# Layer-2 layernorm inverse square root moved from VectorE to GpSimd, with re-timed side work in the attention schedule

A Trainium2 kernel in raw Bass, reviewed for correctness before it was run.

## The reference

~~~python
import numpy as np
import jax
import jax.numpy as jnp
def _softmax(x, axis=-1):
    return jax.nn.softmax(x, axis=axis)
def _gelu(x):
    return jax.nn.gelu(x, approximate=True)
def _silu(x):
    return jax.nn.silu(x)
def _sigmoid(x):
    return jax.nn.sigmoid(x)
def _layernorm(x, axis=-1, eps=1e-05):
    m = jnp.mean(x, axis=axis, keepdims=True)
    v = jnp.var(x, axis=axis, keepdims=True)
    return (x - m) / jnp.sqrt(v + eps)
def _scatter_add(tgt, idx, src, axis=0):
    return tgt.at[idx].add(src)
def _segment_sum(src, seg, n):
    return jax.ops.segment_sum(src, seg, n)
kernel_name = 'mk_prb_d2_jaxref_r8_cee307'
def setup_inputs(seed: int=0):
    np.random.seed(seed)
    _w = jnp.asarray
    def _L0_attn_setup():
        import jax, jax.numpy as jnp
        import numpy as np
        DIM = 128
        N_HEADS = 16
        HEAD_DIM = DIM // N_HEADS
        D_LATENT = 32
        B, T = (1, 512)
        key = jax.random.key(seed)
        ks = jax.random.split(key, 6)
        s = 0.02
        return {'x': jax.random.normal(ks[0], (B, T, DIM), dtype=jnp.float32), 'W_DKV': jax.random.normal(ks[1], (DIM, D_LATENT), dtype=jnp.float32) * s, 'W_UK': jax.random.normal(ks[2], (D_LATENT, DIM), dtype=jnp.float32) * s, 'W_UV': jax.random.normal(ks[3], (D_LATENT, DIM), dtype=jnp.float32) * s, 'W_UQ': jax.random.normal(ks[4], (DIM, DIM), dtype=jnp.float32) * s, 'W_O': jax.random.normal(ks[5], (DIM, DIM), dtype=jnp.float32) * s}
    _L0_attn_in = _L0_attn_setup()
    def _L0_ffn_setup():
        import jax, jax.numpy as jnp
        import numpy as np
        BLOCK = 16
        _GRID = jnp.array([0.0, 0.5, 1.0, 1.5, 2.0, 3.0, 4.0, 6.0], dtype=jnp.float32)
        _MID = jnp.array([0.25, 0.75, 1.25, 1.75, 2.5, 3.5, 5.0], dtype=jnp.float32)
        def fp4_quant_dequant(x):
            shape = x.shape
            xb = x.reshape(shape[:-1] + (shape[-1] // BLOCK, BLOCK))
            scale = jnp.max(jnp.abs(xb), axis=-1, keepdims=True) / 6.0
            scale = jnp.maximum(scale, jnp.float32(1e-12))
            xn = xb / scale
            idx = jnp.searchsorted(_MID, jnp.abs(xn))
            q = _GRID[idx] * jnp.sign(xn) * scale
            return q.reshape(shape)
        def fp4_linear(x, w):
            xq = fp4_quant_dequant(x)
            wq = fp4_quant_dequant(w)
            return jnp.einsum('bsk,nk->bsn', xq, wq)
        key = jax.random.key(seed)
        k1, k2, k3, k4 = jax.random.split(key, 4)
        H, I = (128, 352)
        x = jax.random.normal(k1, (4, 512, H), dtype=jnp.float32)
        w_gate = jax.random.normal(k2, (I, H), dtype=jnp.float32) * 0.02
        w_up = jax.random.normal(k3, (I, H), dtype=jnp.float32) * 0.02
        w_down = jax.random.normal(k4, (H, I), dtype=jnp.float32) * 0.02
        return {'x': x, 'w_gate': w_gate, 'w_up': w_up, 'w_down': w_down}
    _L0_ffn_in = _L0_ffn_setup()
    def _L1_attn_setup():
        import jax, jax.numpy as jnp
        import numpy as np
        D_MODEL = 128
        NHEAD = 16
        HEAD_DIM = D_MODEL // NHEAD
        SCALE = float(np.sqrt(HEAD_DIM))
        key = jax.random.key(seed)
        ks = jax.random.split(key, 6)
        B, T = (2, 256)
        x = jax.random.normal(ks[0], (B, T, D_MODEL), dtype=jnp.float32)
        s = 1.0 / np.sqrt(D_MODEL)
        qkv_w = jax.random.uniform(ks[1], (3 * D_MODEL, D_MODEL), jnp.float32, -s, s)
        qkv_b = jax.random.uniform(ks[2], (3 * D_MODEL,), jnp.float32, -s, s)
        out_w = jax.random.uniform(ks[3], (D_MODEL, D_MODEL), jnp.float32, -s, s)
        out_b = jax.random.uniform(ks[4], (D_MODEL,), jnp.float32, -s, s)
        decay_alpha = jnp.full((NHEAD,), 0.1, dtype=jnp.float32)
        return {'x': x, 'qkv_w': qkv_w, 'qkv_b': qkv_b, 'out_w': out_w, 'out_b': out_b, 'decay_alpha': decay_alpha}
    _L1_attn_in = _L1_attn_setup()
    def _L1_ffn_setup():
        import jax, jax.numpy as jnp
        import numpy as np
        E, D, H = (32, 128, 128)
        TOP_K = 2
        key = jax.random.key(seed)
        k0, k1, k2, k3 = jax.random.split(key, 4)
        x = jax.random.normal(k0, (2, 256, D), dtype=jnp.float32)
        Wg = jax.random.normal(k1, (D, E), dtype=jnp.float32) * 0.02
        W1 = jax.random.normal(k2, (E, D, H), dtype=jnp.float32) * 0.02
        b1 = jnp.zeros((E, H), dtype=jnp.float32)
        W2 = jax.random.normal(k3, (E, H, D), dtype=jnp.float32) * 0.02
        b2 = jnp.zeros((E, D), dtype=jnp.float32)
        return {'x': x, 'Wg': Wg, 'W1': W1, 'b1': b1, 'W2': W2, 'b2': b2}
    _L1_ffn_in = _L1_ffn_setup()
    _d = {'L0_attn_x': _L0_attn_in['x'], 'L0_attn_W_DKV': _L0_attn_in['W_DKV'], 'L0_attn_W_UK': _L0_attn_in['W_UK'], 'L0_attn_W_UV': _L0_attn_in['W_UV'], 'L0_attn_W_UQ': _L0_attn_in['W_UQ'], 'L0_attn_W_O': _L0_attn_in['W_O'], 'L0_ffn_w_gate': _L0_ffn_in['w_gate'], 'L0_ffn_w_up': _L0_ffn_in['w_up'], 'L0_ffn_w_down': _L0_ffn_in['w_down'], 'L1_attn_qkv_w': _L1_attn_in['qkv_w'], 'L1_attn_qkv_b': _L1_attn_in['qkv_b'], 'L1_attn_out_w': _L1_attn_in['out_w'], 'L1_attn_out_b': _L1_attn_in['out_b'], 'L1_attn_decay_alpha': _L1_attn_in['decay_alpha'], 'L1_ffn_Wg': _L1_ffn_in['Wg'], 'L1_ffn_W1': _L1_ffn_in['W1'], 'L1_ffn_b1': _L1_ffn_in['b1'], 'L1_ffn_W2': _L1_ffn_in['W2'], 'L1_ffn_b2': _L1_ffn_in['b2']}
    _x0 = _d['L0_attn_x']
    _d['L0_attn_x'] = jax.random.normal(jax.random.fold_in(jax.random.key(seed), 1), (8, 512, 128), dtype=_x0.dtype)
    del _x0
    return _d
def reference(L0_attn_x, L0_attn_W_DKV, L0_attn_W_UK, L0_attn_W_UV, L0_attn_W_UQ, L0_attn_W_O, L0_ffn_w_gate, L0_ffn_w_up, L0_ffn_w_down, L1_attn_qkv_w, L1_attn_qkv_b, L1_attn_out_w, L1_attn_out_b, L1_attn_decay_alpha, L1_ffn_Wg, L1_ffn_W1, L1_ffn_b1, L1_ffn_W2, L1_ffn_b2):
    def _L0_attn_ref(x, W_DKV, W_UK, W_UV, W_UQ, W_O):
        import jax, jax.numpy as jnp
        import numpy as np
        DIM = 128
        N_HEADS = 16
        HEAD_DIM = DIM // N_HEADS
        D_LATENT = 32
        B, T = (1, 512)
        b, t, d = x.shape
        h, hd = (N_HEADS, HEAD_DIM)
        c_kv = x @ W_DKV
        k = (c_kv @ W_UK).reshape(b, t, h, hd)
        v = (c_kv @ W_UV).reshape(b, t, h, hd)
        q = (x @ W_UQ).reshape(b, t, h, hd)
        scale = 1.0 / jnp.sqrt(jnp.asarray(hd, x.dtype))
        scores = jnp.einsum('bqhd,bkhd->bhqk', q, k) * scale
        causal = jnp.tril(jnp.ones((t, t), dtype=bool))
        scores = jnp.where(causal, scores, jnp.asarray(-jnp.inf, scores.dtype))
        probs = jax.nn.softmax(scores, axis=-1)
        ctx = jnp.einsum('bhqk,bkhd->bqhd', probs, v).reshape(b, t, d)
        return ctx @ W_O
    def _L0_ffn_ref(x, w_gate, w_up, w_down):
        import jax, jax.numpy as jnp
        import numpy as np
        BLOCK = 16
        _GRID = jnp.array([0.0, 0.5, 1.0, 1.5, 2.0, 3.0, 4.0, 6.0], dtype=jnp.float32)
        _MID = jnp.array([0.25, 0.75, 1.25, 1.75, 2.5, 3.5, 5.0], dtype=jnp.float32)
        def fp4_quant_dequant(x):
            shape = x.shape
            xb = x.reshape(shape[:-1] + (shape[-1] // BLOCK, BLOCK))
            scale = jnp.max(jnp.abs(xb), axis=-1, keepdims=True) / 6.0
            scale = jnp.maximum(scale, jnp.float32(1e-12))
            xn = xb / scale
            idx = jnp.searchsorted(_MID, jnp.abs(xn))
            q = _GRID[idx] * jnp.sign(xn) * scale
            return q.reshape(shape)
        def fp4_linear(x, w):
            xq = fp4_quant_dequant(x)
            wq = fp4_quant_dequant(w)
            return jnp.einsum('bsk,nk->bsn', xq, wq)
        gate = fp4_linear(x, w_gate)
        y = fp4_linear(x, w_up)
        h = jax.nn.silu(gate) * y
        return fp4_linear(h, w_down)
    def _L1_attn_ref(x, qkv_w, qkv_b, out_w, out_b, decay_alpha):
        import jax, jax.numpy as jnp
        import numpy as np
        D_MODEL = 128
        NHEAD = 16
        HEAD_DIM = D_MODEL // NHEAD
        SCALE = float(np.sqrt(HEAD_DIM))
        B, T, D = x.shape
        qkv = x @ qkv_w.T + qkv_b
        qkv = qkv.reshape(B, T, 3, NHEAD, HEAD_DIM).transpose(2, 0, 3, 1, 4)
        q, k, v = (qkv[0], qkv[1], qkv[2])
        logits = jnp.einsum('bhqd,bhkd->bhqk', q, k) / SCALE
        pos = jnp.arange(T, dtype=jnp.float32)
        dist = jnp.abs(pos[None, :] - pos[:, None])
        alpha = jax.nn.softplus(decay_alpha)
        logits = logits - alpha[:, None, None] * dist[None]
        attn = jax.nn.softmax(logits, axis=-1)
        out = jnp.einsum('bhqk,bhkd->bhqd', attn, v)
        out = out.transpose(0, 2, 1, 3).reshape(B, T, D)
        out = out @ out_w.T + out_b
        return out
    def _L1_ffn_ref(x, Wg, W1, b1, W2, b2):
        import jax, jax.numpy as jnp
        import numpy as np
        E, D, H = (32, 128, 128)
        TOP_K = 2
        orig_shape = x.shape
        xf = x.reshape(-1, x.shape[-1])
        scores = jax.nn.softmax(xf @ Wg, axis=-1)
        top_w, top_idx = jax.lax.top_k(scores, TOP_K)
        top_w = jax.nn.softmax(top_w, axis=-1)
        combine = jnp.sum(jax.nn.one_hot(top_idx, E, dtype=xf.dtype) * top_w[..., None], axis=1)
        hdn = jax.nn.gelu(jnp.einsum('td,edh->eth', xf, W1) + b1[:, None, :], approximate=False)
        y_e = jnp.einsum('eth,ehd->etd', hdn, W2) + b2[:, None, :]
        y = jnp.einsum('etd,te->td', y_e, combine)
        return y.reshape(orig_shape)
    x = L0_attn_x
    xn = _layernorm(x, axis=-1)
    x = x + _L0_attn_ref(xn, L0_attn_W_DKV, L0_attn_W_UK, L0_attn_W_UV, L0_attn_W_UQ, L0_attn_W_O) + _L0_ffn_ref(xn, L0_ffn_w_gate, L0_ffn_w_up, L0_ffn_w_down)
    xn = _layernorm(x, axis=-1)
    x = x + _L1_attn_ref(xn, L1_attn_qkv_w, L1_attn_qkv_b, L1_attn_out_w, L1_attn_out_b, L1_attn_decay_alpha) + _L1_ffn_ref(xn, L1_ffn_Wg, L1_ffn_W1, L1_ffn_b1, L1_ffn_W2, L1_ffn_b2)
    return x
_drawn_inputs = setup_inputs
def setup_inputs(seed=0):
    import zlib
    import numpy as np
    out = dict(_drawn_inputs(seed))
    spreads = {'L1_attn_decay_alpha': (0.10000000149011612, 0.6),
     'L1_ffn_b1': (0.0, 0.8),
     'L1_ffn_b2': (0.0, 0.1)}
    factors = {'L0_attn_W_DKV': 8.0,
     'L0_attn_W_UK': 8.0,
     'L0_attn_W_UV': 8.0,
     'L0_attn_W_UQ': 8.0,
     'L0_attn_W_O': 8.0,
     'L0_ffn_w_gate': 4.307,
     'L0_ffn_w_up': 4.183,
     'L0_ffn_w_down': 4.118,
     'L1_ffn_W1': 3.053,
     'L1_ffn_W2': 2.758,
     'L1_attn_qkv_b': 3.832}
    for name, (base, spread) in spreads.items():
        noise = np.random.default_rng([zlib.crc32(name.encode()), seed]).standard_normal(out[name].shape)
        drawn = base * np.exp(spread * noise) if base else spread * noise
        out[name] = jnp.asarray(drawn.astype(out[name].dtype))
    for name, factor in factors.items():
        out[name] = (out[name] * factor).astype(out[name].dtype)
    return out
~~~

## The kernel before

This version passed the check below.

Parts that the change does not touch are left out, as marked.

~~~python
from contextlib import ExitStack
import numpy as np
import concourse.bass as bass
from concourse import mybir
F32 = mybir.dt.float32
BF16 = mybir.dt.bfloat16
I32 = mybir.dt.int32
ALU = mybir.AluOpType
ACT = mybir.ActivationFunctionType
AX = mybir.AxisListType.X
P = 128
D = 128
SEQS = 8
T = 512
NT = T // P
TILES = SEQS * NT
HEADS = 16
HD = D // HEADS
LATENT = 32
FF = 352
FFC = 3
BLK = 16
EXPERTS = 32
SLOT_TILES = 96
HALF = HEADS // 2
PAIRS = HALF // 2
GROUP = 4
STEP_GROUPS = 3
LAYER_HALVES = 2 * SEQS
HALVES = 2 * LAYER_HALVES
STEPS = HALVES + 2
SCATTER_STEPS = range(LAYER_HALVES + 4, LAYER_HALVES + 8)
EXPERT_STEPS = range(LAYER_HALVES + 8, LAYER_HALVES + 16)
assert SLOT_TILES == STEP_GROUPS * GROUP * len(EXPERT_STEPS)
ROW = D + 1
NO_TOKEN = 2 * TILES * P
EPS = 1e-5
SCALE = float(1.0 / np.sqrt(np.float32(HD)))
Q_PARTS = (0, 0, 0, 1, 1, 2)
K_PARTS = (0, 1, 2, 0, 1, 0)
PRODUCT_ROWS = len(Q_PARTS) * HD
BIAS_ROWS = 2 * 2 * 3
MAX_ROW = PRODUCT_ROWS + BIAS_ROWS
ROWS = MAX_ROW + 3
A_ROWS = MAX_ROW
HEAD_ROWS = 64
assert ROWS <= HEAD_ROWS
NEG = -1e30
ROUND = 1.5 * 2.0 ** 23
def score_units(layer):
    a, b = [], []
    if layer == 1:
        a = [(i, [2 * p, 2 * p + 1]) for p in range(PAIRS) for i in range(NT)]
        b = [(kt, [2 * p, 2 * p + 1]) for kt in range(NT) for p in range(PAIRS)]
    else:
        heads_at_once = {1: 8, 2: 4, 3: 2, 4: 2}
        for i in reversed(range(NT)):
            n = heads_at_once[i + 1]
            a += [(i, list(range(h, h + n))) for h in range(0, HALF, n)]
        for kt in range(NT):
            n = heads_at_once[NT - kt]
            b += [(kt, list(range(h, h + n))) for h in range(0, HALF, n)]
    return a, b
PV_LAG = 1
RING = 4
BANK_PAIRS = 3
def value_groups(layer):
    units = score_units(layer)[1]
    groups, heads = [], 4
    for m, (kt, hs) in enumerate(units):
        if heads >= 4:
            groups.append([])
            heads = 0
        groups[-1].append(m)
        heads += len(hs)
    assert heads >= 4
    return groups
def projections(layer):
    return ["C", "Q", "K"] if layer == 0 else ["Q", "K"]
def layer_of(half):
    return half // LAYER_HALVES
def finished(k):
    return (k - 4) // 2 if k % 2 == 0 else 2 * SEQS - 1
def routing_steps():
    at = {k: [] for k in range(STEPS)}
    for b in range(SEQS):
        k = 2 * b + 4
        if k < LAYER_HALVES:
            at[k] += [(9, ("LS", b))]
            at[k + 1] += [(3, ("RS", b)), (4, ("LN", b)), (6, ("XT", b)), (8, ("LG", b)), (9, ("R0", b))]
            at[k + 2] += [(2, ("R1", b)), (3, ("R2", b)), (4, ("R3", b)), (6, ("R4", b)), (8, ("R5", b)), (10, ("RN", b))]
            at[k + 3] += [(1, ("R6", b)), (2, ("R7", b))]
        else:
            at[k] += [(6, ("LS", b)), (7, ("RS", b)), (9, ("LN", b)), (11, ("XT", b)), (13, ("LG", b))]
            at[k + 1] += [(s, ("R%d" % j, b)) for j, s in enumerate((3, 4, 5, 6, 7, 8, 11, 12))] + [(10, ("RN", b))]
    return at
def script(k):
    units_a = list(range(len(score_units(layer_of(k))[0]))) if k < HALVES else []
    units_b = list(range(len(score_units(layer_of(k - 2))[1]))) if k >= 2 else []
    out = []
    if k == 0:
        out += [("PJ", p) for p in projections(0)]
    n_slots = len(units_a) or 16
    wide = n_slots == 16
    side = list(routing_steps()[k])
    if 1 <= k <= HALVES:
        side += [(0, ("MS", 0)), (2, ("MT", 0))]
    if k % 2 == 0:
        if k >= 4:
            side += [(1, ("OT", 1)), (3, ("ONT", 0)), (5, ("WO", 0))]
        if k < HALVES:
            side.append((12 if k in EXPERT_STEPS else 8 if wide else 7, ("V", 0)))
        if k // 2 + 1 < 2 * SEQS:
            layer = (k // 2 + 1) // SEQS
            at = {"C": 4, "Q": 6, "K": 8} if layer == 0 else {"Q": 7, "K": 9 if wide else 8}
            side += [(at[p], ("PN", p)) for p in projections(layer)]
    elif k >= 3:
        side.append((1, ("OT", 0)))
    if k == LAYER_HALVES + 3:
        side += [(12, ("F", 0)), (13, ("TE", 0)), (14, ("F", 1)), (15, ("F", 2))]
    if k in SCATTER_STEPS[1:3]:
        first = 4 * (k - SCATTER_STEPS[1])
        at = range(4, 12) if k % 2 else (4, 6, 10, 11, 12, 13, 14, 15)
        side += list(zip(at, [(what, b) for b in range(first, first + 4) for what in ("CT", "CB")]))
    if k in EXPERT_STEPS:
        at = (4, 6, 8, 10, 11, 11, 13, 14, 15) if k % 2 == 0 else (3, 4, 5, 8, 9, 9, 12, 13, 14)
        side += list(zip(at, [(what, e) for what in ("EX", "EH", "EY") for e in range(STEP_GROUPS)]))
    done_b = 0
    groups = value_groups(layer_of(k - 2)) if units_b else []
    due = 0
    for s in range(n_slots):
        here = [what for at, what in side if at == s]
        upto = len(units_b) * (s + 1) // n_slots
        while done_b < upto:
            out.append(("B", done_b))
            done_b += 1
        if s in units_a and ("A", s) not in out:
            out.append(("A", s))
        while due < len(groups) and done_b > groups[due][-1] + PV_LAG:
            out.append(("PV", due))
            due += 1
        if ("EH", 1) in here:
# ... lines 143 to 145 left out
    if units_b:
        out += [("PV", m) for m in range(due, len(groups))]
        out.append(("OC", 0))
    if k == STEPS - 1:
        out += [("OT", 1), ("ONT", 0), ("WO", 0)]
    return out
class Counts:
    def __init__(self, per_step):
        self.c = [0]
        for n in per_step:
            self.c.append(self.c[-1] + n)
    def at(self, k):
        return self.c[k]
ROUTE = tuple("R%d" % j for j in range(8))
MISC = ("PJ", "PN", "V", "MT", "OT", "ONT", "WO", "EX", "EH", "EY", "XT", "LG", "RN", "TE", "CT", "CB")
class Net:
# ... lines 162 to 164 left out
    def sb(self, name, shape, dt=F32, ctx=None):
        return (ctx or self.ctx).enter_context(self.nc.sbuf_tensor(name, shape, dt))
    def pb(self, name, shape, dt=F32, ctx=None):
        return (ctx or self.ctx).enter_context(self.nc.psum_tensor(name, shape, dt))
    def sem(self, name, ctx=None):
        return (ctx or self.ctx).enter_context(self.nc.semaphore(name))
    def dram(self, name, shape, dt=F32):
        return self.nc.dram_tensor(name, shape, dt, kind="Internal").ap()
def allocate_constants(n):
# ... lines 174 to 187 left out
    n.slot_tile = n.sb("slot_tile", [SLOT_TILES, 1])
    n.row_id = n.sb("row_id", [P, 2, TILES], I32)
    n.mean = n.sb("mean", [P, TILES])
    n.rstd = n.sb("rstd", [P, TILES])
    n.alpha_parts = n.sb("alpha_parts", [P, 3, HEADS // 2 + 1])
    n.Q = n.sb("Q", [P, 4, PAIRS, T], BF16)
# ... lines 194 to 220 left out
def load_stack(n, sp, half):
    t = half % 2
    for s, dst in enumerate((n.Q, n.K)):
        src = n.scr[half // 2 % 2, s, HALF * t:HALF * (t + 1)].rearrange("(q two) r t -> two r q t", two=2)
        for b in range(2):
            sp.dma_start(dst[HEAD_ROWS * b:HEAD_ROWS * b + PRODUCT_ROWS, half % 4], src[b]).then_inc(n.stack_loaded[half % 4], 16)
def split_in_three(n, pool, f, parts3, base, done):
    pool.tensor_tensor(f, f, parts3[0], ALU.subtract).then_inc(n.split_step, 1)
    pool.wait_ge(n.split_step, base + 1)
    pool.tensor_tensor(parts3[1], f, n.zeros[0:f.shape[0], :], ALU.add).then_inc(n.split_step, 1)
    pool.wait_ge(n.split_step, base + 2)
    pool.tensor_tensor(parts3[2], f, parts3[1], ALU.subtract).then_inc(done, 1)
QUANT_STEPS = 7
UP = 2.0 ** 64
OVER_TWO = 0x20800000
HALVES_AT_TWO = 0x0B400000
HALVES_UP = 1.5 * 2.0 ** -42
def quant_scales(dve, v, am, sc, rs, sem, base):
    dve.tensor_reduce(am, v, AX, ALU.max, apply_absolute_value=True).then_inc(sem, 1)
    dve.wait_ge(sem, base + 1)
    dve.tensor_scalar(sc, am, float(np.float32(1.0 / 6.0)) * UP, float(np.float32(1e-12)) * UP, ALU.mult, ALU.max).then_inc(sem, 1)
    dve.wait_ge(sem, base + 2)
    dve.reciprocal(rs, sc).then_inc(sem, 1)
def quant_grid(dve, v, rs, x, unit, sem, base):
    dve.wait_ge(sem, base + 3)
    dve.tensor_tensor(blocks(x), blocks(v), bc(rs, BLK), ALU.mult).then_inc(sem, 1)
    dve.wait_ge(sem, base + 4)
    dve.tensor_scalar(unit.bitcast(I32), x.bitcast(I32), OVER_TWO, HALVES_AT_TWO, ALU.bitwise_and, ALU.bitwise_or
                      ).then_inc(sem, 1)
    dve.wait_ge(sem, base + 5)
# ... lines 251 to 264 left out
def first_layer_ffn(n):
    nc, I = n.nc, n.ins
    HW = NT * FF
    A = HEADS // 2 + 1
    W = 2 * FFC * D + FF
    rem = FF - 2 * P
    x_v = I["L0_attn_x"].rearrange("b (i p) d -> p (b i) d", p=P)
    with ExitStack() as c:
# ... lines 273 to 276 left out
        st = n.sb("bn", [P, TILES, 6], ctx=c)
        dm, m2, sd = (n.sb("bn_" + x, [P, TILES], ctx=c) for x in ("dm", "m2", "sd"))
        wguT = n.sb("wguT", [P, 2 * FF], ctx=c)
        wdT = n.sb("wdT", [P, FFC, D], ctx=c)
# ... lines 281 to 300 left out
        S = {x: n.sem("ffn_" + x, c) for x in (
# ... lines 302 to 311 left out
        STATS = TILES + 8
        with nc.Block() as block:
# ... lines 314 to 356 left out
            def _(dve):
# ... lines 358 to 376 left out
                def statistics():
# ... lines 378 to 383 left out
                    dve.tensor_tensor(n.mean[:], st[:, :, 1], st[:, :, 4], ALU.add).then_inc(bn_step, 1)
                    dve.tensor_tensor(dm[:], st[:, :, 1], st[:, :, 4], ALU.subtract).then_inc(bn_step, 1)
                    dve.tensor_tensor(m2[:], st[:, :, 2], st[:, :, 5], ALU.add).then_inc(bn_step, 1)
                    dve.wait_ge(bn_step, v + 3)
                    dve.tensor_scalar(n.mean[:], n.mean[:], 0.5, None, ALU.mult).then_inc(bn_step, 1)
                    dve.tensor_tensor(dm[:], dm[:], dm[:], ALU.mult).then_inc(bn_step, 1)
                    dve.wait_ge(bn_step, v + 5)
                    dve.scalar_tensor_tensor(m2[:], dm[:], float(P // 4), m2[:], ALU.mult, ALU.add).then_inc(bn_step, 1)
                    dve.wait_ge(bn_step, v + 6)
                    dve.tensor_scalar(m2[:], m2[:], 1.0 / D, EPS, ALU.mult, ALU.add).then_inc(bn_step, 1)
                    dve.wait_ge(sd_ready, 1)
                    dve.reciprocal(n.rstd[:], sd[:]).then_inc(bn_step, 1)
                def scales(w, b, p):
                    dve.wait_ge(*((S["normed"], 2 * b + 2) if w == "x" else (S["h_ready"], NT * b + NT)))
# ... lines 398 to 445 left out
            def _(act):
# ... lines 447 to 500 left out
                act.wait_ge(bn_step, TILES + 7)
                act.activation(sd[:], m2[:], ACT.Sqrt).then_inc(sd_ready, 1)
                run_ffn_steps([(1, a5), (1, a5_rest), (0, a10), (2, a1_rest)], project)
            @block.gpsimd
            def _(pool):
                def nx(b, p):
# ... lines 507 to 514 left out
                    pool.wait_ge(S["normed"], 2 * b + 1)
                    pool.tensor_tensor(xv, xv, bc(n.rstd[:, tiles], D), ALU.mult).then_inc(S["normed"], 1)
                def scale(w, b, p, turned):
                    pool.wait_ge(S[w + "_grid"], QUANT_STEPS * (b + 1))
# ... lines 519 to 640 left out
def load_attention_weights(n, sp, layer):
# ... lines 642 to 653 left out
    for j in range(4):
        for r in range(4):
            loads.append((a["o"][32 * j + HD * r:32 * j + HD * (r + 1), :], wo_v[j, r]))
    for dst, src in loads:
        sp.dma_start(dst, src).then_inc(n.aw_loaded[layer], 16)
    return 16 * len(loads)
def attention(n):
    nc, I = n.nc, n.ins
    with ExitStack() as c:
        L = "a_"
        W = n.aw
        Q, K, V = n.Q, n.K, n.V
# ... lines 666 to 673 left out
        ON = n.sb(L + "ON", [P, NT, D], ctx=c)
        ONT = n.sb(L + "ONT", [P, T], ctx=c)
# ... lines 676 to 678 left out
        a_ready = n.sem(L + "scores_for_max_ready", c)
        a_free = n.sem(L + "maxima_taken", c)
        b_ready = n.sem(L + "scores_for_exp_ready", c)
        p_ready = n.sem(L + "exp_ready", c)
        pv_done = n.sem(L + "pv_done", c)
        o_copied = n.sem(L + "outputs_copied", c)
        den_ready = n.sem(L + "den_ready", c)
        misc_ready, misc_free, parts_ready, parts_written = n.misc_ready, n.misc_free, n.parts_ready, n.parts_written
        xnT_loaded, stack_loaded = n.xnT_loaded, n.stack_loaded
        max_split = n.sem(L + "max_split", c)
        max_loaded = [n.sem(L + f"max_loaded{s}", c) for s in range(4)]
        xn1 = n.sb("xn1", [P, NT, D], ctx=c)
        xnT1 = n.sb("xnT1", [P, T], ctx=c)
        stats = n.sb("ln_stats", [P, NT, 6], ctx=c)
        mean, dm, m2, rstd = (n.sb("ln_" + x, [P, NT], ctx=c) for x in ("mean", "dm", "m2", "rstd"))
        ln_step, xn_ready, xnT1_stored, eyes, bias_scaled, xn_copied = (
            n.sem(x, c) for x in ("ln_step", "xn_ready", "xnT1_stored", "alpha_eyes", "bias_scaled", "xn_copied"))
        xn_all = n.slots_flat[:, 0:TILES * ROW].rearrange("p (t d) -> p t d", d=ROW)
        ids = n.slots_flat[:, 0:TILES * ROW].bitcast(I32).rearrange("p (t d) -> p t d", d=ROW)[:, :, D]
        units = [score_units(x) for x in range(2)]
        scripts = [script(k) for k in range(STEPS)]
        def counts(*kinds):
            return Counts([sum(x[0] in kinds for x in scripts[k]) for k in range(STEPS)])
        nA, nB, nM, nO = counts("A"), counts("B"), counts(*MISC), counts("OC")
        nPV, nMT, nOT = counts("PV"), counts("MT"), counts("OT")
        nQK = Counts([sum(x[0] in ("PJ", "PN") and x[1] != "C" for x in scripts[k]) for k in range(STEPS)])
        group_of_unit = [nPV.at(k) + j for k in range(2, STEPS)
                         for j, members in enumerate(value_groups(layer_of(k - 2))) for _ in members]
        in_order = [(what, (nA if what == "A" else nB).at(k) + arg) for k in range(STEPS)
                    for what, arg in scripts[k] if what in ("A", "B")]
        place_of = {x: r for r, x in enumerate(in_order)}
        def wait_for_banks(pe, what, u):
# ... lines 711 to 715 left out
        def ot_index(k, pos):
            return nOT.at(k) + sum(x[0] == "OT" for x in scripts[k][:pos])
        def misc_index(k, pos):
            return nM.at(k) + sum(x[0] in MISC for x in scripts[k][:pos])
        def find_misc(k, what):
            return misc_index(k, scripts[k].index(what))
        logits_taken = {arg: misc_index(k, pos) + 1 for k in range(STEPS)
                        for pos, (what, arg) in enumerate(scripts[k]) if what == "LG"}
        xn_turned = {arg: misc_index(k, pos) + 1 for k in range(STEPS)
                     for pos, (what, arg) in enumerate(scripts[k]) if what == "XT"}
        def loads(half):
            return half // 4 + 1
# ... lines 728 to 730 left out
        xs = n.slots_flat[:, 0:G3 * GROUP * ROW].rearrange("p (e t d) -> p e t d", e=G3, t=GROUP)
        xs_id = n.slots_flat[:, 0:G3 * GROUP * ROW].bitcast(I32).rearrange("p (e t d) -> p e t d", e=G3, t=GROUP)
        wsz = 2 * D + 1
        w0 = G3 * GROUP * ROW
# ... lines 735 to 740 left out
        E = EXPERTS
# ... lines 742 to 745 left out
        ys = [spare[:, 0, :], spare[:, 1, :], before[:, 0:NT * D // E, :].rearrange("p t e -> p (t e)")]
        sent_id = n.sb("r_sent_id", [P, 2, G3, GROUP], I32, ctx=c)
        slot_sum = n.sb("r_slot_sum", [P, 2, TILES], ctx=c)
        tail = TILES * ROW
# ... lines 750 to 769 left out
        def expert_round(k):
            return k - EXPERT_STEPS[0] + 1
        with nc.Block() as block:
            @block.sync
            def _(sp):
# ... lines 775 to 803 left out
                def step(k):
                    for pos, (what, arg) in enumerate(scripts[k]):
                        if what == "PN" and arg == "K":
                            write_parts(k, (k // 2 + 1) % 2, False)
                        elif what == "MT":
                            sp.wait_ge(misc_free, misc_index(k, pos) + 1)
                            for b in range(2):
# ... lines 811 to 814 left out
                            if k % 2 == 1 and (k + 1) // 2 + 1 < 2 * SEQS:
                                b = (k + 1) // 2 + 1
                                if b >= SEQS:
                                    sp.wait_ge(xnT1_stored, 16 * (b + 1 - SEQS))
                                load_xnT(n, sp, b)
                        elif what in ("EX", "EY") and k != EXPERT_STEPS[-1]:
                            group = STEP_GROUPS * (k - EXPERT_STEPS[0] + 1) + arg
                            sp.wait_ge(misc_free, misc_index(k, pos) + 1)
                            if what == "EX":
                                sp.dma_start(xs[:, arg], slot_rows(n.xs_dram, group)).then_inc(xs_loaded[arg], 16)
                            else:
                                load_weights(arg, group * GROUP)
                        elif what == "XT":
                            sp.wait_ge(misc_free, misc_index(k, pos) + 1)
                            b = arg
                            sp.dma_start(n.xnT1_dram[b:b + 1].rearrange("o d t -> d (o t)"), xnT1[:]).then_inc(xnT1_stored, 16)
                    if k + 2 < HALVES:
                        if k >= 2:
# ... lines 833 to 835 left out
                        load_stack(n, sp, k + 2)
                        if LAYER_HALVES <= k + 2 < LAYER_HALVES + 4:
                            load_bias_rows(k + 2)
                    if k == 3:
                        load_attention_weights(n, sp, 1)
                    if k == EXPERT_STEPS[0] - 1:
                        sp.wait_ge(misc_free, find_misc(SCATTER_STEPS[2], ("CB", SEQS - 1)) + 1)
                        sp.wait_ge(placed, 16 * 2 * TILES)
# ... lines 844 to 846 left out
                    if k == HALVES:
                        for e in range(STEP_GROUPS):
                            sp.wait_ge(results_sent[e], 16 * GROUP * len(EXPERT_STEPS))
                        for b in range(4):
                            load_results(b)
# ... lines 852 to 862 left out
            def _(pe):
# ... lines 864 to 877 left out
                def step(k):
                    t = k % 2
                    for pos, (what, arg) in enumerate(scripts[k]):
# ... lines 881 to 903 left out
                        elif what == "V":
# ... lines 905 to 912 left out
                            m.then_inc(misc_ready, 1)
                        elif what == "MT":
                            pe.wait_ge(max_split, 4 * nMT.at(k) + 4)
                            for i in range(NT):
# ... lines 917 to 919 left out
                        elif what == "XT":
                            pe.wait_ge(xn_ready, arg + 1)
                            for i in range(NT):
                                m = pe.transpose(psM[:, i * P:(i + 1) * P], xn1[:, i, :], n.ident[:])
# ... lines 924 to 970 left out
                        elif what == "A":
# ... lines 972 to 974 left out
                            if arg == 0:
                                pe.wait_ge(stack_loaded[k % 4], stacks(k))
                                if k == LAYER_HALVES:
                                    pe.wait_ge(eyes, 3)
                            banks = psS[:, wait_for_banks(pe, "A", u)]
                            w = T if layer == 1 else (i + 1) * P
# ... lines 981 to 1016 left out
                        elif what == "PV":
# ... lines 1018 to 1032 left out
                            m.then_inc(pv_done, 1)
                        elif what == "OT":
                            pe.wait_ge(o_copied, nO.at(k) + (1 if k == STEPS - 1 and arg == 1 else 0))
                            for i in range(NT):
# ... lines 1037 to 1053 left out
            def _(act):
                def project(k, pos, b, arg):
# ... lines 1056 to 1060 left out
                    s = "QK".index(arg)
                    done = nQK.at(k) + (2 if scripts[k][pos][0] == "PN" and k == 0 else 0)
                    if done:
                        act.wait_ge(parts_ready, done)
                        act.wait_ge(parts_written, 96 * done)
                    bias, scale = (0.0, 1.0) if layer == 0 else (W[1]["bk"][:], 1.0)
                    if arg == "Q":
# ... lines 1068 to 1071 left out
                def step(k):
                    if k == LAYER_HALVES - 3:
                        act.wait_ge(n.aw_loaded[1], 16 * 23)
                        act.activation(W[1]["bqs"][:], W[1]["bq"][:], ACT.Copy, scale=SCALE).then_inc(bias_scaled, 1)
                        act.wait_ge(bias_scaled, 1)
                    for pos, (what, arg) in enumerate(scripts[k]):
                        if what == "PN":
                            project(k, pos, k // 2 + 1, arg)
                        elif what == "MT":
                            act.wait_ge(misc_ready, misc_index(k, pos) + 1)
                            if k > 2:
# ... lines 1083 to 1094 left out
                        elif what == "OC":
                            act.wait_ge(pv_done, nPV.at(k + 1))
                            act.activation(Ob[:, k % 2, :], psO[:], ACT.Copy).then_inc(o_copied, 1)
                        elif what == "XT":
                            act.wait_ge(misc_ready, misc_index(k, pos) + 1)
                            if arg:
                                act.wait_ge(xnT1_stored, 16 * arg)
                            act.activation(xnT1[:], psM[:], ACT.Copy).then_inc(misc_free, 1)
                        elif what == "R0":
                            act.wait_ge(shifted, arg + 1)
                            act.activation(pr[:], pr[:], ACT.Exp).then_inc(acted, 1)
# ... lines 1106 to 1125 left out
            def _(dve):
# ... lines 1127 to 1139 left out
                def route(b, stage):
# ... lines 1141 to 1143 left out
                    mx, sm, rs, top1, top2, id1, dif, id2, w_0 = (small[:, j, :] for j in range(9))
                    if stage == "R0":
                        dve.wait_ge(misc_free, logits_taken[b])
                        then(dve.tensor_reduce(mx, logits[:], AX, ALU.max))
# ... lines 1148 to 1158 left out
                    elif stage == "R4":
                        find_top(top2)
                    elif stage == "R5":
                        mark_top(id2, hot_b[1])
                        dve.tensor_tensor(count[:], hot_b[0], hot_b[1], ALU.add).then_inc(count_ready, 1)
                        dve.tensor_tensor(dif, top2, top1, ALU.subtract).then_inc(gap_ready, 1)
                    elif stage == "R6":
                        dve.wait_ge(acted, 2 * b + 2)
                        then(dve.tensor_scalar(w_0, dif, 1.0, None, ALU.add))
                        then(dve.reciprocal(weight[0], w_0))
                        then(dve.tensor_tensor(weight[1], dif, weight[0], ALU.mult))
                    elif stage == "R7":
                        then(dve.tensor_tensor(pr[:], hot_b[0], bc(weight[0], E), ALU.mult))
                        then(dve.tensor_tensor(eq[:], hot_b[1], bc(weight[1], E), ALU.mult))
                        dve.tensor_tensor(combine[:, tiles, :], eq[:], pr[:], ALU.add).then_inc(combined, 1)
                def inverse_root(y, v, t):
                    then(dve.tensor_scalar(y.bitcast(I32), v.bitcast(I32), -0.5, float(0x5F3759DF), ALU.mult, ALU.add))
                    for _ in range(3):
                        then(dve.scalar_tensor_tensor(t, y, -0.5, y, ALU.mult, ALU.mult))
                        then(dve.tensor_tensor(t, t, v, ALU.mult))
                        then(dve.scalar_tensor_tensor(y, t, 1.5, y, ALU.add, ALU.mult))
                def place(stage):
                    if stage == 0:
                        then(dve.tensor_scalar(nt[:], run[:], 1.0 / P, (P - 1) / P - 0.498, ALU.mult, ALU.add))
                        then(dve.tensor_scalar(nt[:], nt[:], ROUND, None, ALU.add))
                        then(dve.tensor_scalar(nt[:], nt[:], -ROUND, None, ALU.add))
                        then(dve.tensor_copy(ends[0][:], nt[:]))
                        for at, d in enumerate((1, 2, 4, 8, 16)):
                            src, dst = ends[at % 2], ends[1 - at % 2]
                            dve.tensor_copy(dst[:, 0:d], src[:, 0:d])
                            then(dve.tensor_tensor(dst[:, d:], src[:, d:], src[:, :E - d], ALU.add))
                        then(dve.tensor_scalar(cmp[:], ends[1][0:SLOT_TILES, :], n.slot_tile[:], None, ALU.is_le))
                        then(dve.tensor_reduce(te[:], cmp[:], AX, ALU.add))
                        dve.tensor_scalar(te[:], te[:], float(E - 1), None, ALU.min).then_inc(te_ready, 1)
                        then(dve.tensor_tensor(first[:], ends[1][:], nt[:], ALU.subtract))
                        then(dve.tensor_scalar(first[:], first[:], float(P), None, ALU.mult))
                        then(dve.tensor_tensor(before[:], before[:], first[:].unsqueeze(1).broadcast_to([P, TILES, E]), ALU.add))
                    else:
# ... lines 1197 to 1217 left out
                def step(k):
                    for pos, (what, arg) in enumerate(scripts[k]):
                        if what == "A":
# ... lines 1221 to 1224 left out
                            dve.wait_ge(a_ready, u + 1)
                            pairs = len(heads) // 2
                            src = psS[:, place_of["A", u] % BANK_PAIRS, :, 0:pairs * w].rearrange("p b (x w) -> p b x w", w=w)
                            dve.tensor_reduce(maxes[:, k % 2, i, :, heads[0] // 2:heads[0] // 2 + pairs], src, AX,
                                              ALU.max, negate=True).then_inc(a_free, 1)
                        elif what == "MS":
                            dve.wait_ge(a_free, nA.at(k))
                            if k > 1:
                                dve.wait_ge(misc_ready, find_misc(k - 1, ("MT", 0)) + 1)
                            split_max(maxes[:, (k - 1) % 2], 4 * nMT.at(k))
                        elif what == "LS":
                            b = arg
                            dve.wait_ge(misc_free, find_misc(k, ("WO", 0)) + 1)
                            for i in range(NT):
                                dve.bn_stats(stats[:, i, :], n.x[:, b * NT + i, :]).then_inc(ln_step, 1)
                            dve.wait_ge(ln_step, 9 * b + 4)
                            dve.tensor_tensor(mean[:], stats[:, :, 1], stats[:, :, 4], ALU.add).then_inc(ln_step, 1)
                            dve.tensor_tensor(dm[:], stats[:, :, 1], stats[:, :, 4], ALU.subtract).then_inc(ln_step, 1)
                            dve.tensor_tensor(m2[:], stats[:, :, 2], stats[:, :, 5], ALU.add).then_inc(ln_step, 1)
                            dve.wait_ge(ln_step, 9 * b + 7)
                            dve.tensor_scalar(mean[:], mean[:], 0.5, None, ALU.mult).then_inc(ln_step, 1)
                            dve.tensor_tensor(dm[:], dm[:], dm[:], ALU.mult).then_inc(ln_step, 1)
                            dve.wait_ge(ln_step, 9 * b + 9)
                        elif what == "RS":
                            then(dve.scalar_tensor_tensor(m2[:], dm[:], float(P // 4), m2[:], ALU.mult, ALU.add))
                            then(dve.tensor_scalar(m2[:], m2[:], 1.0 / D, EPS, ALU.mult, ALU.add))
                            inverse_root(rstd[:], m2[:], dm[:])
                        elif what == "LN":
                            b = arg
                            if b:
                                dve.wait_ge(xn_copied, b)
                                dve.wait_ge(misc_ready, xn_turned[b - 1])
                            for i in range(NT):
                                m = dve.tensor_scalar(xn1[:, i, :], n.x[:, b * NT + i, :],
                                                      mean[:, i:i + 1], rstd[:, i:i + 1], ALU.subtract, ALU.mult)
                            m.then_inc(xn_ready, 1)
                        elif what == "LG":
                            dve.wait_ge(misc_ready, misc_index(k, pos) + 1)
                            dve.tensor_copy(logits[:], psM[:, 0:NT * E].rearrange("p (i e) -> p i e", e=E)).then_inc(misc_free, 1)
                        elif what in ROUTE:
                            route(arg, what)
                        elif what == "RN":
                            b = arg
                            dve.wait_ge(misc_ready, misc_index(k, pos) + 1)
                            then(dve.tensor_tensor(before[:, b * NT:(b + 1) * NT, :],
# ... lines 1270 to 1291 left out
                        elif what == "V":
# ... lines 1293 to 1298 left out
                            m.then_inc(misc_free, 1)
                        elif what == "OT":
                            if k == STEPS - 1 and arg == 1:
                                for b in range(4, SEQS):
# ... lines 1303 to 1332 left out
            def _(pool):
                def scatter(index):
                    j, t = index // TILES, index % TILES
                    pool.indirect_dma_start(
                        out=n.xs_dram, out_offset=bass.IndirectOffsetOnAxis(ap=n.slots[:, j, t:t + 1], axis=0),
                        in_=n.slots_flat[:, t * ROW:(t + 1) * ROW], in_offset=None).then_inc(placed, 16)
                def set_ids(j):
                    pool.tensor_copy(ids, n.row_id[:, j, :]).then_inc(ids_set, 1)
                    pool.wait_ge(ids_set, j + 1)
                def send_result(k, e, i):
                    if i == 0:
                        pool.wait_ge(misc_free, find_misc(k, ("EY", e)) + 1)
                    pool.indirect_dma_start(
                        out=n.y_dram, out_offset=bass.IndirectOffsetOnAxis(ap=sent_id[:, k % 2, e, i:i + 1], axis=0),
                        in_=ys[e][:, i * D:(i + 1) * D], in_offset=None).then_inc(results_sent[e], 16)
                to_send = []
                def step(k):
                    splits = nQK.at(k) + (2 if k == 0 else 0)
                    for pos, (what, arg) in enumerate(scripts[k]):
                        if what == "PN" and arg != "C":
                            pool.wait_ge(misc_free, misc_index(k, pos) + 1)
                            s = "QK".index(arg)
                            split_in_three(n, pool, qkf[:, s, :], [parts[:, s, x, :] for x in range(3)], 2 * splits, parts_ready)
                            splits += 1
                        elif what == "LN":
                            b = arg
                            pool.wait_ge(xn_ready, b + 1)
                            pool.tensor_tensor(xn_all[:, b * NT:(b + 1) * NT, 0:D], xn1[:],
                                               n.zeros[:].rearrange("p (i d) -> p i d", d=D), ALU.add).then_inc(xn_copied, 1)
                        elif what == "A" and k in SCATTER_STEPS:
                            index = len(units[1][0]) * (k - SCATTER_STEPS[0]) + arg
                            if index % TILES == 0:
                                pool.wait_ge(xn_copied, SEQS)
                                if index:
                                    pool.wait_ge(placed, 16 * TILES)
                                set_ids(index // TILES)
                                pool.wait_ge(slots_ready, index // TILES + 1)
                            pool.wait_ge(a_free, nA.at(k) + arg)
                            scatter(index)
                        elif what == "EY":
# ... lines 1373 to 1379 left out
                    if 1 <= k <= 3:
                        pool.tensor_tensor(
                            n.alpha_eye[:, :, k - 1], n.eye[:].unsqueeze(1).broadcast_to([P, HEADS // 2, HEAD_ROWS]),
                            n.alpha_parts[:, k - 1, 1:].unsqueeze(2).broadcast_to([P, HEADS // 2, HEAD_ROWS]), ALU.mult
                        ).then_inc(eyes, 1)
                for k in range(STEPS):
                    step(k)
def program(nc, ins, out):
    n = Net(nc, ins, out)
    with n.ctx:
# ... lines 1390 to 1394 left out
        n.alpha_eye = n.sb("alpha_eye", [P, HEADS // 2, 3, HEAD_ROWS], BF16)
        n.slots = n.sb("slots", [P, 2, TILES], I32)
        n.weights = n.sb("weights", [P, 2, TILES])
        n.tile_expert = n.sb("tile_expert", [1, SLOT_TILES], I32)
        attention(n)
INPUTS = ['L0_attn_x', 'L0_attn_W_DKV', 'L0_attn_W_UK', 'L0_attn_W_UV', 'L0_attn_W_UQ', 'L0_attn_W_O',
# ... lines 1401 to 1403 left out
def const_arrays():
# ... lines 1405 to 1424 left out
    return {
        "c_ident": np.eye(P, dtype=np.float32),
        "c_eye": np.tile(np.eye(HEAD_ROWS, dtype=np.float32), (2, 1)),
# ... lines 1428 to 1433 left out
        "c_qpat": np.tile(pat.reshape(-1, T), (2, 1)),
# ... lines 1435 to 1439 left out
def kernel(**inputs):
# ... lines 1441 to 1445 left out
    a["alpha_rows"] = np.tile(np.repeat(a["L1_attn_decay_alpha"], 4), 2).reshape(P, 1)
# ... lines 1447 to 1452 left out
    ins = {k: nc.dram_tensor("in_" + k, v.shape, mybir.dt.from_np(v.dtype), kind="ExternalInput").ap()
           for k, v in a.items()}
    out = nc.dram_tensor("out", (SEQS, T, D), F32, kind="ExternalOutput").ap()
# ... lines 1456 to 1459 left out
~~~

## The change

The Newton iterations for the second layernorm's 1/sqrt leave the busy VectorE and run on GpSimd. VectorE keeps the statistics and the bit-trick first guess (new entry LT). GpSimd runs three Newton rounds (RS), and VectorE picks up `rstd` at LN. Two new semaphores, `root_guessed` and `rooted`, carry the hand-over. The maxima transposes, the odd-step output transpose, the latent projection and R7 move to other slots so that engines wait less on each other.

~~~diff
--- before.py
+++ after.py
@@ -60,8 +60,9 @@
         for kt in range(NT):
             n = heads_at_once[NT - kt]
             b += [(kt, list(range(h, h + n))) for h in range(0, HALF, n)]
     return a, b
+RS_STEPS = 12
 PV_LAG = 1
 RING = 4
 BANK_PAIRS = 3
 def value_groups(layer):
@@ -86,13 +87,13 @@
     for b in range(SEQS):
         k = 2 * b + 4
         if k < LAYER_HALVES:
             at[k] += [(9, ("LS", b))]
-            at[k + 1] += [(3, ("RS", b)), (4, ("LN", b)), (6, ("XT", b)), (8, ("LG", b)), (9, ("R0", b))]
+            at[k + 1] += [(3, ("LT", b)), (4, ("RS", b)), (6, ("LN", b)), (7, ("XT", b)), (9, ("LG", b)), (10, ("R0", b))]
             at[k + 2] += [(2, ("R1", b)), (3, ("R2", b)), (4, ("R3", b)), (6, ("R4", b)), (8, ("R5", b)), (10, ("RN", b))]
-            at[k + 3] += [(1, ("R6", b)), (2, ("R7", b))]
+            at[k + 3] += [(1, ("R6", b)), (4 if k + 3 < LAYER_HALVES else 2, ("R7", b))]
         else:
-            at[k] += [(6, ("LS", b)), (7, ("RS", b)), (9, ("LN", b)), (11, ("XT", b)), (13, ("LG", b))]
+            at[k] += [(6, ("LS", b)), (7, ("LT", b)), (8, ("RS", b)), (10, ("LN", b)), (11, ("XT", b)), (13, ("LG", b))]
             at[k + 1] += [(s, ("R%d" % j, b)) for j, s in enumerate((3, 4, 5, 6, 7, 8, 11, 12))] + [(10, ("RN", b))]
     return at
 def script(k):
     units_a = list(range(len(score_units(layer_of(k))[0]))) if k < HALVES else []
@@ -103,20 +104,20 @@
     n_slots = len(units_a) or 16
     wide = n_slots == 16
     side = list(routing_steps()[k])
     if 1 <= k <= HALVES:
-        side += [(0, ("MS", 0)), (2, ("MT", 0))]
+        side += [(0, ("MS", 0)), (2 if k in EXPERT_STEPS else 4 if k % 2 == 0 else 5, ("MT", 0))]
     if k % 2 == 0:
         if k >= 4:
             side += [(1, ("OT", 1)), (3, ("ONT", 0)), (5, ("WO", 0))]
         if k < HALVES:
             side.append((12 if k in EXPERT_STEPS else 8 if wide else 7, ("V", 0)))
         if k // 2 + 1 < 2 * SEQS:
             layer = (k // 2 + 1) // SEQS
-            at = {"C": 4, "Q": 6, "K": 8} if layer == 0 else {"Q": 7, "K": 9 if wide else 8}
+            at = {"C": 2, "Q": 6, "K": 8} if layer == 0 else {"Q": 7, "K": 9 if wide else 8}
             side += [(at[p], ("PN", p)) for p in projections(layer)]
     elif k >= 3:
-        side.append((1, ("OT", 0)))
+        side.append((1 if k in EXPERT_STEPS else 2, ("OT", 0)))
     if k == LAYER_HALVES + 3:
         side += [(12, ("F", 0)), (13, ("TE", 0)), (14, ("F", 1)), (15, ("F", 2))]
     if k in SCATTER_STEPS[1:3]:
         first = 4 * (k - SCATTER_STEPS[1])
@@ -690,10 +691,11 @@
         xn1 = n.sb("xn1", [P, NT, D], ctx=c)
         xnT1 = n.sb("xnT1", [P, T], ctx=c)
         stats = n.sb("ln_stats", [P, NT, 6], ctx=c)
         mean, dm, m2, rstd = (n.sb("ln_" + x, [P, NT], ctx=c) for x in ("mean", "dm", "m2", "rstd"))
-        ln_step, xn_ready, xnT1_stored, eyes, bias_scaled, xn_copied = (
-            n.sem(x, c) for x in ("ln_step", "xn_ready", "xnT1_stored", "alpha_eyes", "bias_scaled", "xn_copied"))
+        ln_step, xn_ready, xnT1_stored, eyes, bias_scaled, xn_copied, root_guessed, rooted = (
+            n.sem(x, c) for x in ("ln_step", "xn_ready", "xnT1_stored", "alpha_eyes", "bias_scaled", "xn_copied",
+                                  "root_guessed", "rooted"))
         xn_all = n.slots_flat[:, 0:TILES * ROW].rearrange("p (t d) -> p t d", d=ROW)
         ids = n.slots_flat[:, 0:TILES * ROW].bitcast(I32).rearrange("p (t d) -> p t d", d=ROW)[:, :, D]
         units = [score_units(x) for x in range(2)]
         scripts = [script(k) for k in range(STEPS)]
@@ -1170,14 +1172,8 @@
                     elif stage == "R7":
                         then(dve.tensor_tensor(pr[:], hot_b[0], bc(weight[0], E), ALU.mult))
                         then(dve.tensor_tensor(eq[:], hot_b[1], bc(weight[1], E), ALU.mult))
                         dve.tensor_tensor(combine[:, tiles, :], eq[:], pr[:], ALU.add).then_inc(combined, 1)
-                def inverse_root(y, v, t):
-                    then(dve.tensor_scalar(y.bitcast(I32), v.bitcast(I32), -0.5, float(0x5F3759DF), ALU.mult, ALU.add))
-                    for _ in range(3):
-                        then(dve.scalar_tensor_tensor(t, y, -0.5, y, ALU.mult, ALU.mult))
-                        then(dve.tensor_tensor(t, t, v, ALU.mult))
-                        then(dve.scalar_tensor_tensor(y, t, 1.5, y, ALU.add, ALU.mult))
                 def place(stage):
                     if stage == 0:
                         then(dve.tensor_scalar(nt[:], run[:], 1.0 / P, (P - 1) / P - 0.498, ALU.mult, ALU.add))
                         then(dve.tensor_scalar(nt[:], nt[:], ROUND, None, ALU.add))
@@ -1236,22 +1232,27 @@
                             b = arg
                             dve.wait_ge(misc_free, find_misc(k, ("WO", 0)) + 1)
                             for i in range(NT):
                                 dve.bn_stats(stats[:, i, :], n.x[:, b * NT + i, :]).then_inc(ln_step, 1)
+                        elif what == "LT":
+                            b = arg
                             dve.wait_ge(ln_step, 9 * b + 4)
+                            if b:
+                                dve.wait_ge(rooted, RS_STEPS * b)
                             dve.tensor_tensor(mean[:], stats[:, :, 1], stats[:, :, 4], ALU.add).then_inc(ln_step, 1)
                             dve.tensor_tensor(dm[:], stats[:, :, 1], stats[:, :, 4], ALU.subtract).then_inc(ln_step, 1)
                             dve.tensor_tensor(m2[:], stats[:, :, 2], stats[:, :, 5], ALU.add).then_inc(ln_step, 1)
                             dve.wait_ge(ln_step, 9 * b + 7)
                             dve.tensor_scalar(mean[:], mean[:], 0.5, None, ALU.mult).then_inc(ln_step, 1)
                             dve.tensor_tensor(dm[:], dm[:], dm[:], ALU.mult).then_inc(ln_step, 1)
                             dve.wait_ge(ln_step, 9 * b + 9)
-                        elif what == "RS":
                             then(dve.scalar_tensor_tensor(m2[:], dm[:], float(P // 4), m2[:], ALU.mult, ALU.add))
                             then(dve.tensor_scalar(m2[:], m2[:], 1.0 / D, EPS, ALU.mult, ALU.add))
-                            inverse_root(rstd[:], m2[:], dm[:])
+                            dve.tensor_scalar(rstd[:].bitcast(I32), m2[:].bitcast(I32), -0.5, float(0x5F3759DF), ALU.mult, ALU.add
+                                              ).then_inc(root_guessed, 1)
                         elif what == "LN":
                             b = arg
+                            dve.wait_ge(rooted, RS_STEPS * (b + 1))
                             if b:
                                 dve.wait_ge(xn_copied, b)
                                 dve.wait_ge(misc_ready, xn_turned[b - 1])
                             for i in range(NT):
@@ -1344,8 +1345,21 @@
                         pool.wait_ge(misc_free, find_misc(k, ("EY", e)) + 1)
                     pool.indirect_dma_start(
                         out=n.y_dram, out_offset=bass.IndirectOffsetOnAxis(ap=sent_id[:, k % 2, e, i:i + 1], axis=0),
                         in_=ys[e][:, i * D:(i + 1) * D], in_offset=None).then_inc(results_sent[e], 16)
+                def inverse_root(b):
+                    pool.wait_ge(root_guessed, b + 1)
+                    done = RS_STEPS * b
+                    for _ in range(3):
+                        pool.tensor_tensor(dm[:], rstd[:], rstd[:], ALU.mult).then_inc(rooted, 1)
+                        pool.wait_ge(rooted, done + 1)
+                        pool.tensor_tensor(dm[:], dm[:], m2[:], ALU.mult).then_inc(rooted, 1)
+                        pool.wait_ge(rooted, done + 2)
+                        pool.tensor_scalar(dm[:], dm[:], -0.5, 1.5, ALU.mult, ALU.add).then_inc(rooted, 1)
+                        pool.wait_ge(rooted, done + 3)
+                        pool.tensor_tensor(rstd[:], rstd[:], dm[:], ALU.mult).then_inc(rooted, 1)
+                        done += 4
+                        pool.wait_ge(rooted, done)
                 to_send = []
                 def step(k):
                     splits = nQK.at(k) + (2 if k == 0 else 0)
                     for pos, (what, arg) in enumerate(scripts[k]):
@@ -1353,8 +1367,10 @@
                             pool.wait_ge(misc_free, misc_index(k, pos) + 1)
                             s = "QK".index(arg)
                             split_in_three(n, pool, qkf[:, s, :], [parts[:, s, x, :] for x in range(3)], 2 * splits, parts_ready)
                             splits += 1
+                        elif what == "RS":
+                            inverse_root(arg)
                         elif what == "LN":
                             b = arg
                             pool.wait_ge(xn_ready, b + 1)
                             pool.tensor_tensor(xn_all[:, b * NT:(b + 1) * NT, 0:D], xn1[:],
~~~

## The check

The check is the build for the chip, then a run in the instruction-level simulator with its race detector on. The run must end, and the outputs must be finite and agree with the reference within bounds. The ways it can end:

A. it passes
B. a data race: two accesses to the same memory (SBUF, PSUM or DRAM) that nothing orders, a PSUM bank conflict among them
C. a semaphore race: a wait that different increments can meet, or an increment or clear that is not ordered with a wait and can change what the wait sees
D. deadlock or hang: instructions wait on each other for ever, whether the build finds the cycle, the simulator stops, or the run times out
E. NaN or inf turns up in an output or on the way
F. wrong values: finite, but they differ from the reference by more than the check allows
G. a read of memory that was never written or still holds another tile's data, or an access out of bounds
H. the build refuses the kernel: no space, an operand or instruction that the hardware rules do not allow, or a check of the builder such as low-precision accumulation
I. the chip stops the program with an error

## The review, before the run

**Hand-over of `dm`, `m2`, `rstd` (new sharing between engines).** VectorE writes all three in LT. Its last write, the guess into `rstd`, increments `root_guessed`; the `m2` and `dm` operations before it are closed by `then` or by `ln_step` waits. GpSimd starts with `pool.wait_ge(root_guessed, b + 1)`. VectorE reads `rstd` in LN only after `dve.wait_ge(rooted, RS_STEPS * (b + 1))`. The next LT overwrites the buffers after `dve.wait_ge(rooted, RS_STEPS * b)`. RAW, WAR and WAW are all covered.

**Counts.** One RS makes 3 rounds × 4 increments = 12 = `RS_STEPS`. Inside round r of sequence b the waits are 12b+4r+1 to 12b+4r+4, each after its own increment. Only GpSimd increments `rooted` and only VectorE increments `root_guessed`, so no foreign increment can meet these waits. `ln_step` still gets 4 in LS and 5 in LT, 9 per sequence, matching 9b+4, 9b+7 and 9b+9.

**Same-engine dependences.** The Trainium skill's GPSIMD page says consecutive Pool instructions do not order the cores against each other. Each dependent pair here has a wait between, and each core stays on its own partitions.

**Dropped entries.** `script` silently loses a side item whose slot is at least `n_slots`. Layer-0 steps have 4+4+2+1 = 11 slots, 0 to 10. The new places there are LT 3, RS 4, LN 6, XT 7, LG 9, R0 10, R7 4, MT 4 or 5, C 2 and OT 2, all inside. Steps 16 and 18 have 16 slots and use at most 13.

**Deadlock.** All engines walk one script, so a cycle needs a wait on a later entry. LT, RS, LN and XT keep that order in steps 5 to 15 and in 16 and 18. In 16 and 18 GpSimd splits Q (7) before RS (8); that split needs only Q's own `misc_free`, which does not depend on LN (10). LN's `xn_copied` and `xn_turned` waits refer to b-1.

**psM and the misc order.** Indices are recomputed from `scripts`, and neither LT nor RS is in `MISC`, so the counts stay consistent. The visible psM consumers wait on `misc_ready` and increment `misc_free` once. In even steps from 4 on, outside `EXPERT_STEPS`, the order becomes OT, C (where there is one), ONT, MT, WO; ONT still follows OT and WO still follows ONT. At step 21 MT now falls between CT 0 and CB 0. WO already fell between CT and CB at step 22, so that pair did not rely on adjacency in psM.

**Later MT.** MS of step k+1 waits on `find_misc(k - 1, ("MT", 0))` relative to itself, an earlier entry. The max rows are used by B one step later. The xnT load rides on odd MT, now slot 5, still before C at slot 2 of the next step. The `xnT1_stored` wait is safe: sequence 8 loads at step 13, its XT ran at step 5; the last, sequence 15, loads at step 27 after XT at step 18.

**R7 at slot 4.** It uses `pr` and `eq`; the next R0 is at slot 10. At step 17 it stays at slot 2, ahead of R0 of sequence 6 at slot 3.

**`stats`, `mean`, `xn1`.** LT(b) runs before LS(b+1), for instance step 15 against step 16. LN(b-1) finishes reading `mean` long before LT(b). The later LN reads an `n.x` that layer 1 first changes at step 20; the last LN is at step 18.

**Numerics.** y·(1.5 − 0.5·v·y²), three rounds from the same guess, is the old formula with its products regrouped.

**Least trust.** `pool.tensor_scalar` with two immediates on GpSimd, since the visible Pool code uses only `tensor_tensor` and copies. It is fp32 SBUF, [128, 4], with no PSUM operand. Next is the MT/CT/CB interleave at step 21, where CT's destination is not shown.

Chances: A 89%, B 3%, C 1%, D 2%, E 0.5%, F 1.5%, G 0.5%, H 2%, I 0.5%.
Forecast: A.

## The result

The version passed the check.

## An earlier try

An earlier version of this change failed with a data race:

~~~text
RaceCondition: Single-core race (core 0)
WRITE(r_pr) without proper synchronization with prior op WRITE(r_pr) which is DVE instruction #826, but this WRITE is only synchronized with DVE instructions through #825.
Prior Instruction I-21332 : DVE TensorTensor wait:S[r_chain]>=140 out=[dt.float32@r_pr_set:[[128, 128], [1, 128]]] in=[dt.float32@r_logits_set:[[128, 128], [1, 128]], dt.float32@r_small_set:[[36, 128], [1, 4], [0, 32]]] op=AluOpType.subtract  update:S[r_shifted]++1
Current Instruction I-21335 : DVE TensorTensor out=[dt.float32@r_pr_set:[[128, 128], [1, 128]]] in=[dt.bfloat16@slots_flat_set+8896:[[12352, 128], [1, 128]], dt.float32@weights_set+20:[[64, 128], [1, 4], [0, 32]]] op=AluOpType.mult  update:S[r_chain]++1
~~~

From that version to this one:

~~~diff
--- before.py
+++ after.py
@@ -84,19 +84,19 @@
     return (k - 4) // 2 if k % 2 == 0 else 2 * SEQS - 1
 def routing_steps():
     at = {k: [] for k in range(STEPS)}
     for b in range(SEQS):
         k = 2 * b + 4
         if k < LAYER_HALVES:
             at[k] += [(9, ("LS", b))]
             at[k + 1] += [(3, ("LT", b)), (4, ("RS", b)), (6, ("LN", b)), (7, ("XT", b)), (9, ("LG", b)), (10, ("R0", b))]
             at[k + 2] += [(2, ("R1", b)), (3, ("R2", b)), (4, ("R3", b)), (6, ("R4", b)), (8, ("R5", b)), (10, ("RN", b))]
-            at[k + 3] += [(1, ("R6", b)), (4, ("R7", b))]
+            at[k + 3] += [(1, ("R6", b)), (4 if k + 3 < LAYER_HALVES else 2, ("R7", b))]
         else:
             at[k] += [(6, ("LS", b)), (7, ("LT", b)), (8, ("RS", b)), (10, ("LN", b)), (11, ("XT", b)), (13, ("LG", b))]
             at[k + 1] += [(s, ("R%d" % j, b)) for j, s in enumerate((3, 4, 5, 6, 7, 8, 11, 12))] + [(10, ("RN", b))]
     return at
 def script(k):
     units_a = list(range(len(score_units(layer_of(k))[0]))) if k < HALVES else []
     units_b = list(range(len(score_units(layer_of(k - 2))[1]))) if k >= 2 else []
     out = []
     if k == 0:
~~~

## Which parts matter

Each of these was run through the same check:

- the change without its part at lines 1348 to 1357 (from `to_send = []`) of the kernel before: deadlocked ("DeadlockException: Deadlock detected! / simulate(): machine quiescent with 65 timeline(s) still parked — deadlock: /   core 0 I-1523: parked on SemWait { wait: SyncWait { sync_type: semaphore, id: 103, ant_name: Some("misc_read"), wait_mode: sem_ge_imm, wait_value: Some(26), wait_reg: None }, receive_overhead_ns: 0 }")

## Why

The change holds because the new hand-over is closed in both directions and the moved entries keep the order their shared buffers need. One run and one earlier try show what two of the riskiest places depend on.

**Hand-over of `dm`, `m2` and `rstd`.** VectorE writes all three in LT. Its last write, the guess into `rstd`, carries `root_guessed`, and GpSimd starts with `pool.wait_ge(root_guessed, b + 1)`. VectorE reads `rstd` in LN after `dve.wait_ge(rooted, RS_STEPS * (b + 1))`. It overwrites the buffers in the next LT after `dve.wait_ge(rooted, RS_STEPS * b)`.

**The count.** Three rounds of four increments give 12, which equals `RS_STEPS`. A larger `RS_STEPS` would stop LN at b = 0, since GpSimd next waits in its own LN for `xn_ready`. A smaller one would let LN read `rstd` before the last multiply. Neither was run.

**The run without the GpSimd part.** That part holds `inverse_root` and the RS branch, so nothing raises `rooted`. In step 5 the order for b = 0 is LT (slot 3), RS (4), LN (6), XT (7).
- VectorE stops in LN, needing `rooted` at 12.
- TensorE's XT needs `xn_ready` at 1, which LN would have raised.
- ScalarE's XT needs `misc_ready`, which TensorE's XT would have raised.

The tool's wait value fits this chain. Steps 0 to 4 hold 7, 1, 5, 2 and 8 MISC entries, 23 in all. Step 5 adds OT and MT, so XT is the 26th, and the parked wait asks for 26. The printed semaphore name is `misc_read`, and the code that names the semaphores is left out. For XT, ScalarE's wait on `misc_ready` and SyncE's wait on `misc_free` both ask for 26, so the count does not say which of the two was parked; both lie downstream of the stopped LN.

**R7 and `pr`.** For b = 5, R7 falls in step 17. There b = 6 already follows the other schedule, with R0 at slot 3. The earlier try put R7 at slot 4 for all of b = 0 to 5, so R7's write to `pr` for b = 5 was issued after R0's write for b = 6, and no wait ordered the two.

The tool shows this. The prior write is the subtract that raises `r_shifted`, and the current one is the multiply reading `weights_set+20`, which is 5 × `NT`. The subtract raises `r_shifted` and not `r_chain`, so R7's chain did not cover it. ScalarE's exponential also works in `pr` after `shifted`, so that content was still needed.

`4 if k + 3 < LAYER_HALVES else 2` changes step 17 alone and puts R7 ahead of R0. In steps 7 to 15, R7 at slot 4 precedes the next R0 at slot 10.

**Slots.** Layer-0 steps have 11 slots, and the latest moved entry, R0, uses slot 10. An entry at slot 11 would have vanished from the script. That was not run.

**Numerics.** The guess is unchanged and stays on VectorE. The new round computes the same y·(1.5 − 0.5·v·y²); only the place of the factor −0.5 moved.

**Not settled.** No run isolates the moves of MT, OT, C or LT, so only the pass speaks for them. In step 21, MT now sits between the first CT and CB, whose code is left out. The pass says nothing of whether the change saves time.

## On a chip

The Trainium skill's GPSIMD page says consecutive GpSimd instructions are not a barrier between its cores; in the code every dependent step of `inverse_root` waits on `rooted`, so that hazard looks closed. Nothing shown settles whether a chip's GpSimd rounds these fp32 steps as the simulator does, or whether the kernel runs faster there.

## The review in hindsight

The review was right, and two steps decided it. The first followed `dm`, `m2` and `rstd` through both directions of the hand-over and matched 3 × 4 increments against `RS_STEPS`. The run without the GpSimd part deadlocked, which fits VectorE waiting in LN for those increments.

The second was the line on `pr`: "At step 17 it stays at slot 2, ahead of R0 of sequence 6 at slot 3." That is the one step that holds both R7 of the first schedule and R0 of the second, and the earlier try raced there when R7 stood at slot 4.

The two places it trusted least, `pool.tensor_scalar` with two immediates and the order of MT, CT and CB at step 21, both came through the check. Its argument on the second was by analogy with WO at step 22, and it said plainly that the destination of CT was not visible. No real flaw stands out.

## What to carry to other kernels

When entries of a shared schedule are moved, list for each scratch buffer who writes it next, and do so at every step where one schedule form overlaps another. The earlier try here raced only at such a seam, where a slot that was safe in the other steps came after the next sequence's write. A wait on a chain semaphore need not cover a write that raises some other semaphore, even on the same engine. When work moves to another engine, match the increments per trip against every wait, and check both the reader of the result and the next writer of the inputs.
